# A change to a kernel

A Trainium2 kernel in raw Bass. Each change is traced through the code before it is run; then its result is given, and at the end why.

## The inputs

From the reference program:

~~~python
kernel_name = 'mk_dlrm_tower_d1_rec_r8_1bae0b'
~~~

The reference program's inputs, by name, type and shape:

~~~text
r_dense_features: float32 [512, 128]
ids: int32 [512, 26]
tbl_0: float32 [1250, 128]
tbl_1: float32 [125000, 128]
tbl_2: float32 [12500, 128]
tbl_3: float32 [1000, 128]
tbl_4: float32 [12500, 128]
tbl_5: float32 [12500, 128]
tbl_6: float32 [1000, 128]
tbl_7: float32 [1250, 128]
tbl_8: float32 [1000, 128]
tbl_9: float32 [1250, 128]
tbl_10: float32 [12500, 128]
tbl_11: float32 [1250, 128]
tbl_12: float32 [12500, 128]
tbl_13: float32 [1000, 128]
tbl_14: float32 [12500, 128]
tbl_15: float32 [12500, 128]
tbl_16: float32 [1000, 128]
tbl_17: float32 [12500, 128]
tbl_18: float32 [12500, 128]
tbl_19: float32 [1000, 128]
tbl_20: float32 [1000, 128]
tbl_21: float32 [1000, 128]
tbl_22: float32 [1000, 128]
tbl_23: float32 [1000, 128]
tbl_24: float32 [1000, 128]
tbl_25: float32 [1000, 128]
W_top1: float32 [607, 512]
b_top1: float32 [512]
W_top2: float32 [512, 256]
b_top2: float32 [256]
W_top3: float32 [256, 1]
~~~

## The kernel

This version passes the check below.

~~~python
import numpy as np
import concourse.bass as bass
from concourse import mybir
from contextlib import ExitStack
F32 = mybir.dt.float32
F32R = mybir.dt.float32r
I32 = mybir.dt.int32
ALU = mybir.AluOpType
ACT = mybir.ActivationFunctionType
B, D, NT = 512, 128, 26
ROWS = [1250, 125000, 12500, 1000, 12500, 12500, 1000, 1250, 1000, 1250, 12500, 1250, 12500, 1000,
        12500, 12500, 1000, 12500, 12500, 1000, 1000, 1000, 1000, 1000, 1000, 1000]
N_ONEHOT = 9
SMALL = [f for f in range(NT) if ROWS[f] == 1000]
ONEHOT = SMALL[len(SMALL) - N_ONEHOT:]
GATHERED = [f for f in range(NT) if f not in ONEHOT]
NG = len(GATHERED)
F = NT + 1
SLOTS = [0] + [f + 1 for f in GATHERED + ONEHOT]
TILES = B // 128
CHUNK = 4
CHUNKS = [(c, min(c + CHUNK, NG + 1)) for c in range(0, NG + 1, CHUNK)]
NC_T = len(CHUNKS)
R = 8
GRP = 32
FP = F - 1
PW = 4 * FP
BANKS = GRP // 4
BLOCKS = [(g, min(8, FP - g), FP - g) for g in range(0, FP, 8)]
ZOFF = [sum(n * w for _, n, w in BLOCKS[:i]) for i in range(len(BLOCKS) + 1)]
ZC = -(-ZOFF[-1] // 128)
H1, H2 = 512, 256
N1, N2 = H1 // 128, H2 // 128
def schedule():
    steps, q = [], 0
    for i in range(N_ONEHOT):
        steps += [("onehot", i), ("chunk", q)]
        q += 1
    for t in range(TILES):
        while q < NC_T * (t + 1):
            steps.append(("chunk", q))
            q += 1
        for b in range(BANKS):
            steps.append(("gram", t, b))
            if t > 0 and b % 2 == 0:
                steps.append((["fold", "top1", "top2", "top3"][b // 2], t - 1))
            if t < TILES - 1 and b % 2 == 1 and q < NC_T * (t + 2):
                steps.append(("chunk", q))
                q += 1
        for k in range(len(BLOCKS)):
            steps.append(("turn", t, k))
    return steps + [(s, TILES - 1) for s in ("fold", "top1", "top2", "top3")]
STEPS = schedule()
XG_RING = 7
OH_RING = 10
TAB_RING = 3
def build(nc, tables, onehot_tables, gather_ids, onehot_ids, dense, w1z, w1d, w2, w3, b1, b2, out):
    with ExitStack() as ctx:
        def sb(name, shape, dt=F32):
            return ctx.enter_context(nc.sbuf_tensor(name, shape, dt))
        def sem(name):
            return ctx.enter_context(nc.semaphore(name))
        xh = sb("xh", [128, TILES, GRP, F, 4], F32R)
        xl = sb("xl", [128, TILES, GRP, F, 4], F32R)
        stage = sb("stage", [128, TAB_RING * (R * D + B)])
        tab = [stage[:, i * R * D:(i + 1) * R * D] for i in range(TAB_RING)]
        ids0 = TAB_RING * R * D
        tab_ids = [stage[:, ids0 + i * B:ids0 + (i + 1) * B].bitcast(I32) for i in range(TAB_RING)]
        gcols = GRP * FP * 4
        gram_sb = stage[0:PW, 0:gcols].rearrange("p (c j) -> p c j", j=GRP)
        z = stage[:, gcols:gcols + 128 * ZC]
        zT = stage[:, gcols + 128 * ZC:gcols + 256 * ZC].rearrange("p (c b) -> p c b", b=128)
        th = sb("th", [128, 2, R, D], F32R)
        tl = sb("tl", [128, 2, R, D], F32R)
        oh = sb("oh", [128, OH_RING, B], F32R)
        xg = sb("xg", [128, XG_RING, CHUNK, D])
        dn = sb("dn", [128, TILES, D])
        dnT = sb("dnT", [128, TILES, 128])
        gids = sb("gids", [128, TILES * NG], I32)
        w1z_sb = sb("w1z_sb", [128, ZC, H1])
        w1d_sb = sb("w1d_sb", [128, 2, H1])
        w2_sb = sb("w2_sb", [128, N1, H2])
        small = sb("small", [128, N2 + N1 + N2])
        w3_sb, b1_sb, b2_sb = small[:, 0:N2], small[:, N2:N2 + N1], small[:, N2 + N1:]
        h1 = sb("h1", [128, N1, 128])
        h2 = sb("h2", [128, N2, 128])
        ident = sb("ident", [128, 128])
        rowno = sb("rowno", [128, R])
        y = sb("y", [1, B])
        wide = [ctx.enter_context(nc.psum_tensor(f"wide{i}", [128, 1024], F32)) for i in range(2)]
        flip = ctx.enter_context(nc.psum_tensor("flip", [128, 512], F32))
        prod = [ctx.enter_context(nc.psum_tensor(f"prod{i}", [128, 512], F32)) for i in range(2)]
        mlp = ctx.enter_context(nc.psum_tensor("mlp", [128, 512], F32))
        gids_in, dense_in, w1_in, w2_in, small_in = map(sem, ("gids_in", "dense_in", "w1_in", "w2_in", "small_in"))
        tab_in = [sem(f"tab_in{i}") for i in range(TAB_RING)]
        xg_in = [sem(f"xg_in{i}") for i in range(XG_RING)]
        ident_zero, ident_ready, rowno_ready = sem("ident_zero"), sem("ident_ready"), sem("rowno_ready")
        th_ready, tl_ready, oh_ready = sem("th_ready"), sem("tl_ready"), sem("oh_ready")
        oh_used, oh_out = sem("oh_used"), sem("oh_out")
        flipped, hi_ready, lo_ready = sem("flipped"), sem("hi_ready"), sem("lo_ready")
        prod_done, prod_out_act, prod_out_dve = sem("prod_done"), sem("prod_out_act"), sem("prod_out_dve")
        turned, z_act, z_dve = sem("turned"), sem("z_act"), sem("z_dve")
        z_pad, wd_ready = sem("z_pad"), sem("wd_ready")
        folded, zT_ready = sem("folded"), sem("zT_ready")
        top1_done, h1_ready, top2_done, h2_ready = map(sem, ("top1_done", "h1_ready", "top2_done", "h2_ready"))
        top3_done, y_ready, y_out = sem("top3_done"), sem("y_ready"), sem("y_out")
        def gathers_before(q):
            return sum(CHUNKS[k % NC_T][1] - max(CHUNKS[k % NC_T][0], 1) for k in range(q % XG_RING, q + 1, XG_RING))
        block = ctx.enter_context(nc.Block())
        @block.sync
        def _(sp):
            sp.dma_start(gids[:, :], gather_ids).then_inc(gids_in, 16)
            def load_table(i):
                if i >= TAB_RING:
                    sp.wait_ge(tl_ready, i - TAB_RING + 1)
                    sp.wait_ge(oh_ready, R * (i - TAB_RING + 1))
                sp.dma_start(tab_ids[i % TAB_RING],
                             onehot_ids[i:i + 1, :].to_broadcast((128, B))).then_inc(tab_in[i % TAB_RING], 16)
                sp.dma_start(tab[i % TAB_RING], onehot_tables[i]).then_inc(tab_in[i % TAB_RING], 16)
            load_table(0)
            load_table(1)
            sp.dma_start(dn[:, :, :], dense).then_inc(dense_in, 16)
            load_table(2)
            sp.dma_start(w1d_sb[:, :, :], w1d).then_inc(w1_in, 16)
            sp.dma_start(w1z_sb[:, :, :], w1z).then_inc(w1_in, 16)
            sp.dma_start(w2_sb[:, :, :], w2).then_inc(w2_in, 16)
            sp.dma_start(w3_sb, w3).then_inc(small_in, 16)
            sp.dma_start(b1_sb, b1).then_inc(small_in, 16)
            sp.dma_start(b2_sb, b2).then_inc(small_in, 16)
            for i in range(TAB_RING, N_ONEHOT):
                load_table(i)
            sp.wait_ge(y_ready, TILES)
            sp.dma_start(out, y[:, :]).then_inc(y_out, 16)
            sp.wait_ge(y_out, 16)
        @block.gpsimd
        def _(pool):
            nc.gpsimd.iota(rowno[:, :], [[1, R]], base=0, channel_multiplier=R,
                           allow_small_or_imprecise_dtypes=True).then_inc(rowno_ready, 1)
            nc.gpsimd.memset(ident[:, :], 0.0).then_inc(ident_zero, 1)
            pool.wait_ge(ident_zero, 1)
            nc.gpsimd.affine_select(out=ident[:, :], in_=ident[:, :], compare_op=ALU.not_equal, fill=1.0, base=0,
                                    pattern=[[-1, 128]], channel_multiplier=1).then_inc(ident_ready, 1)
            pool.wait_ge(gids_in, 16)
            for q in range(TILES * NC_T):
                t, (lo, hi) = q // NC_T, CHUNKS[q % NC_T]
                if q >= XG_RING:
                    pool.wait_ge(flipped, q - XG_RING + 1)
                for s in range(max(lo, 1), hi):
                    n = t * NG + s - 1
                    pool.indirect_dma_start(xg[:, q % XG_RING, s - lo, :], None, tables[s - 1],
                                            bass.IndirectOffsetOnAxis(ap=gids[:, n:n + 1], axis=0)
                                            ).then_inc(xg_in[q % XG_RING], 16)
        @block.scalar
        def _(act):
            def table_hi(i):
                act.wait_ge(tab_in[i % TAB_RING], 32 * (i // TAB_RING + 1))
                if i >= 2:
                    act.wait_ge(oh_used, R * (i - 1))
                nc.scalar.copy(th[:, i % 2, :, :], tab[i % TAB_RING].rearrange("p (r d) -> p r d", d=D)
                               ).then_inc(th_ready, 1)
            table_hi(0)
            for step in STEPS:
                kind, t = step[0], step[1]
                if kind == "onehot":
                    if t + 1 < N_ONEHOT:
                        table_hi(t + 1)
                    act.wait_ge(oh_used, R * (t + 1))
                    slot = NG + 1 + t
                    src = wide[t % 2]
                    nc.scalar.copy(xh[:, :, :, slot, :].rearrange("p t j s -> p (t j) s"),
                                   src[:, 0:B].rearrange("p (j s) -> p j s", s=4))
                    nc.scalar.copy(xl[:, :, :, slot, :].rearrange("p t j s -> p (t j) s"),
                                   src[:, B:2 * B].rearrange("p (j s) -> p j s", s=4)).then_inc(oh_out, 1)
                elif kind == "chunk":
                    q, tile, (lo, hi) = t, t // NC_T, CHUNKS[t % NC_T]
                    act.wait_ge(flipped, q + 1)
                    if lo == 0:
                        nc.scalar.copy(dnT[:, tile, :], flip[:, 0:128])
                    nc.scalar.copy(xh[:, tile, :, lo:hi, :].rearrange("p j f s -> p f j s"),
                                   flip[:, 0:128 * (hi - lo)].rearrange("p (f j s) -> p f j s", j=GRP, s=4)).then_inc(hi_ready, 1)
                elif kind == "gram" and step[2] % 2:
                    b = step[2]
                    act.wait_ge(prod_done, BANKS * t + b + 1)
                    if t: act.wait_ge(turned, len(BLOCKS) * t)
                    nc.scalar.copy(gram_sb[:, :, 4 * b:4 * b + 4],
                                   prod[b % 2][0:PW, 0:4 * PW].rearrange("p (j c) -> p c j", j=4)
                                   ).then_inc(prod_out_act, 1)
                elif kind == "turn":
                    k = step[2]
                    g0, n, w = BLOCKS[k]
                    act.wait_ge(turned, len(BLOCKS) * t + k + 1)
                    if t:
                        act.wait_ge(folded, t)
                    else:
                        act.wait_ge(z_pad, 1)
                    for s in (0, 1):
                        last = nc.scalar.copy(
                            z[32 * s:32 * s + 32, ZOFF[k]:ZOFF[k + 1]].rearrange("p (g f) -> p g f", f=w),
                            wide[k % 2][32 * s:32 * s + 32, 0:128 * n].rearrange("p (g c) -> p g c", c=128)
                            [:, :, 4 * g0 + s:PW:4])
                    last.then_inc(z_act, 1)
                elif kind == "fold":
                    act.wait_ge(folded, t + 1)
                    nc.scalar.copy(zT, mlp[:, 0:128 * ZC].rearrange("p (c b) -> p c b", b=128)).then_inc(zT_ready, 1)
                elif kind == "top1":
                    act.wait_ge(top1_done, t + 1)
                    act.wait_ge(small_in, 48)
                    for n in range(N1):
                        last = nc.scalar.activation(h1[:, n, :], mlp[:, 128 * n:128 * n + 128], ACT.Relu,
                                                    bias=b1_sb[:, n:n + 1])
                    last.then_inc(h1_ready, 1)
                elif kind == "top2":
                    act.wait_ge(top2_done, t + 1)
                    for m in range(N2):
                        last = nc.scalar.activation(h2[:, m, :], mlp[:, 128 * m:128 * m + 128], ACT.Relu,
                                                    bias=b2_sb[:, m:m + 1])
                    last.then_inc(h2_ready, 1)
                elif kind == "top3":
                    act.wait_ge(top3_done, t + 1)
                    nc.scalar.copy(y[:, 128 * t:128 * t + 128], mlp[0:1, 0:128]).then_inc(y_ready, 1)
        @block.vector
        def _(dve):
            def build_onehot(i):
                place = i % TAB_RING
                dve.wait_ge(th_ready, i + 1)
                if i >= 2:
                    dve.wait_ge(oh_used, R * (i - 1))
                nc.vector.tensor_tensor(tl[:, i % 2, :, :], tab[place].rearrange("p (r d) -> p r d", d=D),
                                        th[:, i % 2, :, :].bitcast(F32), ALU.subtract).then_inc(tl_ready, 1)
                for j in range(R):
                    n = R * i + j
                    if n >= OH_RING:
                        dve.wait_ge(oh_used, n - OH_RING + 1)
                    nc.vector.tensor_scalar(oh[:, n % OH_RING, :], tab_ids[place], rowno[:, j:j + 1], None,
                                            ALU.is_equal).then_inc(oh_ready, 1)
            dve.wait_ge(rowno_ready, 1)
            build_onehot(0)
            for step in STEPS:
                kind, t = step[0], step[1]
                if kind == "onehot":
                    if t + 1 < N_ONEHOT:
                        build_onehot(t + 1)
                elif kind == "chunk":
                    q, tile, (lo, hi) = t, t // NC_T, CHUNKS[t % NC_T]
                    dve.wait_ge(hi_ready, q + 1)
                    nc.vector.tensor_tensor(xl[:, tile, :, lo:hi, :].rearrange("p j f s -> p f j s"),
                                            flip[:, 0:128 * (hi - lo)].rearrange("p (f j s) -> p f j s", j=GRP, s=4),
                                            xh[:, tile, :, lo:hi, :].rearrange("p j f s -> p f j s").bitcast(F32),
                                            ALU.subtract).then_inc(lo_ready, 1)
                    if q == N_ONEHOT:
                        dve.wait_ge(w1_in, 32)
                        nc.vector.tensor_tensor(w1d_sb[:, 0, :], w1d_sb[:, 0, :], w1d_sb[:, 1, :], ALU.add
                                                ).then_inc(wd_ready, 1)
                        dve.wait_ge(oh_used, R * N_ONEHOT)
                        nc.vector.memset(z[:, ZOFF[-1]:128 * ZC], 0.0).then_inc(z_pad, 1)
                elif kind == "gram" and step[2] % 2 == 0:
                    b = step[2]
                    dve.wait_ge(prod_done, BANKS * t + b + 1)
                    if t: dve.wait_ge(turned, len(BLOCKS) * t)
                    nc.vector.tensor_copy(gram_sb[:, :, 4 * b:4 * b + 4],
                                          prod[b % 2][0:PW, 0:4 * PW].rearrange("p (j c) -> p c j", j=4)
                                          ).then_inc(prod_out_dve, 1)
                elif kind == "turn":
                    k = step[2]
                    g0, n, w = BLOCKS[k]
                    dve.wait_ge(turned, len(BLOCKS) * t + k + 1)
                    if t:
                        dve.wait_ge(folded, t)
                    for s in (2, 3):
                        last = nc.vector.tensor_copy(
                            z[32 * s:32 * s + 32, ZOFF[k]:ZOFF[k + 1]].rearrange("p (g f) -> p g f", f=w),
                            wide[k % 2][32 * s:32 * s + 32, 0:128 * n].rearrange("p (g c) -> p g c", c=128)
                            [:, :, 4 * g0 + s:PW:4])
                    last.then_inc(z_dve, 1)
        @block.tensor
        def _(pe):
            pe.wait_ge(ident_ready, 1)
            for step in STEPS:
                kind, t = step[0], step[1]
                if kind == "onehot":
                    pe.wait_ge(tl_ready, t + 1)
                    if t >= 2:
                        pe.wait_ge(oh_out, t - 1)
                    acc = wide[t % 2]
                    for j in range(R):
                        n = R * t + j
                        pe.wait_ge(oh_ready, n + 1)
                        nc.tensor.matmul(acc[:, 0:B], th[:, t % 2, j, :], oh[:, n % OH_RING, :],
                                         start=(j == 0), stop=(j == R - 1))
                        nc.tensor.matmul(acc[:, B:2 * B], tl[:, t % 2, j, :], oh[:, n % OH_RING, :],
                                         start=(j == 0), stop=(j == R - 1)).then_inc(oh_used, 1)
                elif kind == "chunk":
                    q, tile, (lo, hi) = t, t // NC_T, CHUNKS[t % NC_T]
                    pe.wait_ge(xg_in[q % XG_RING], 16 * gathers_before(q))
                    if q == 0:
                        pe.wait_ge(dense_in, 16)
                    if q >= 1:
                        pe.wait_ge(lo_ready, q)
                    for s in range(lo, hi):
                        src = dn[:, tile, :] if s == 0 else xg[:, q % XG_RING, s - lo, :]
                        last = nc.tensor.transpose(flip[:, 128 * (s - lo):128 * (s - lo) + 128], src, ident[:, :])
                    last.then_inc(flipped, 1)
                elif kind == "gram":
                    b = step[2]
                    if b == 0:
                        pe.wait_ge(lo_ready, NC_T * (t + 1))
                        pe.wait_ge(oh_out, N_ONEHOT)
                    if BANKS * t + b >= 2:
                        pe.wait_ge(prod_out_act if b % 2 else prod_out_dve, (BANKS * t + b) // 2)
                    for j in range(4 * b, 4 * b + 4):
                        dst = prod[b % 2][0:PW, PW * (j % 4):PW * (j % 4) + PW]
                        sth, stl = (x[:, t, j, 1:F, :].rearrange("p f s -> p (f s)") for x in (xh, xl))
                        mvh, mvl = (x[:, t, j, 0:FP, :].rearrange("p f s -> p (f s)") for x in (xh, xl))
                        nc.tensor.matmul(dst, sth, mvh, start=True, stop=False)
                        nc.tensor.matmul(dst, sth, mvl, start=False, stop=False)
                        last = nc.tensor.matmul(dst, stl, mvh, start=False, stop=True)
                    last.then_inc(prod_done, 1)
                elif kind == "turn":
                    k = step[2]
                    n0 = len(BLOCKS) * t + k
                    if k == 0:
                        pe.wait_ge(prod_out_act, BANKS // 2 * (t + 1))
                        pe.wait_ge(prod_out_dve, BANKS // 2 * (t + 1))
                    if n0 >= 2:
                        pe.wait_ge(z_act, n0 - 1)
                        pe.wait_ge(z_dve, n0 - 1)
                    g0, n, w = BLOCKS[k]
                    for g in range(n):
                        last = nc.tensor.transpose(wide[k % 2][:, 128 * g:128 * g + PW],
                                                   gram_sb[:, 4 * (g0 + g):4 * (g0 + g) + 4, :].rearrange("p s j -> p (s j)"),
                                                   ident[0:PW, 0:PW])
                    last.then_inc(turned, 1)
                elif kind == "fold":
                    pe.wait_ge(z_act, len(BLOCKS) * (t + 1))
                    pe.wait_ge(z_dve, len(BLOCKS) * (t + 1))
                    if t:
                        pe.wait_ge(y_ready, t)
                    for c in range(ZC):
                        last = nc.tensor.transpose(mlp[:, 128 * c:128 * c + 128], z[:, 128 * c:128 * c + 128],
                                                   ident[:, :])
                    last.then_inc(folded, 1)
                elif kind == "top1":
                    pe.wait_ge(zT_ready, t + 1)
                    if t == 0:
                        pe.wait_ge(w1_in, 32)
                        pe.wait_ge(wd_ready, 1)
                    for n in range(N1):
                        dst = mlp[:, 128 * n:128 * n + 128]
                        nc.tensor.matmul(dst, w1d_sb[:, 0, 128 * n:128 * n + 128],
                                         dnT[:, t, :].rearrange("p (j s) -> p s j", s=4), start=True, stop=False)
                        for c in range(ZC):
                            last = nc.tensor.matmul(dst, w1z_sb[:, c, 128 * n:128 * n + 128], zT[:, c, :],
                                                    start=False, stop=(c == ZC - 1))
                    last.then_inc(top1_done, 1)
                elif kind == "top2":
                    pe.wait_ge(h1_ready, t + 1)
                    if t == 0:
                        pe.wait_ge(w2_in, 16)
                    for m in range(N2):
                        for n in range(N1):
                            last = nc.tensor.matmul(mlp[:, 128 * m:128 * m + 128], w2_sb[:, n, 128 * m:128 * m + 128],
                                                    h1[:, n, :], start=(n == 0), stop=(n == N1 - 1))
                    last.then_inc(top2_done, 1)
                elif kind == "top3":
                    pe.wait_ge(h2_ready, t + 1)
                    if t == 0:
                        pe.wait_ge(small_in, 48)
                    for m in range(N2):
                        last = nc.tensor.matmul(mlp[0:1, 0:128], w3_sb[:, m:m + 1], h2[:, m, :],
                                                start=(m == 0), stop=(m == N2 - 1))
                    last.then_inc(top3_done, 1)
def pair_rows():
    i0, i1 = np.triu_indices(F, k=1)
    row = {(a, b): D + n for n, (a, b) in enumerate(zip(i0.tolist(), i1.tolist()))}
    rows = []
    for g0, n, w in BLOCKS:
        for g in range(g0, g0 + n):
            for f in range(g0 + 1, F):
                pair = (min(SLOTS[g], SLOTS[f]), max(SLOTS[g], SLOTS[f]))
                rows.append(row[pair] if f > g else -1)
    return np.array(rows + [-1] * (128 * ZC - len(rows)))
def kernel(**inputs):
    import concourse.bacc as _bacc
    from concourse import mybir as _mybir
    from concourse.bass_utils import run_bass_kernel_spmd as _run
    a = {n: np.asarray(v) for n, v in inputs.items()}
    ids = a["ids"].reshape(TILES, 4, GRP, NT).transpose(0, 2, 1, 3).reshape(TILES, 128, NT)
    dense = a["r_dense_features"].reshape(TILES, 4, GRP, D).transpose(2, 1, 0, 3).reshape(128, TILES, D)
    one = np.zeros((N_ONEHOT, 128 * R, D), np.float32)
    for i, f in enumerate(ONEHOT):
        one[i, :ROWS[f]] = a[f"tbl_{f}"]
    W1 = a["W_top1"]
    rows = pair_rows()
    w1z = np.zeros((128 * ZC, H1), np.float32)
    w1z[rows >= 0] = W1[rows[rows >= 0]]
    arrays = {f"table_{f}": a[f"tbl_{f}"] for f in GATHERED}
    arrays["onehot_tables"] = one.reshape(N_ONEHOT, 128, R * D)
    arrays["gather_ids"] = ids[:, :, GATHERED].transpose(1, 0, 2).reshape(128, TILES * NG)
    arrays["onehot_ids"] = ids[:, :, ONEHOT].transpose(2, 0, 1).reshape(N_ONEHOT, B)
    arrays["dense"] = dense
    arrays["w1z"] = w1z.reshape(ZC, 128, H1).transpose(1, 0, 2)
    arrays["w1d"] = np.stack([W1[:D], W1[-D:]], axis=1)
    arrays["w2"] = a["W_top2"].reshape(N1, 128, H2).transpose(1, 0, 2)
    arrays["w3"] = a["W_top3"].reshape(N2, 128).T
    arrays["b1"] = a["b_top1"].reshape(N1, 128).T
    arrays["b2"] = a["b_top2"].reshape(N2, 128).T
    arrays = {n: np.ascontiguousarray(v) for n, v in arrays.items()}
    nc = _bacc.Bacc("TRN2", target_bir_lowering=False, num_devices=1)
    ap = {n: nc.dram_tensor(n, v.shape, _mybir.dt.from_np(v.dtype), kind="ExternalInput").ap()
          for n, v in arrays.items()}
    out = nc.dram_tensor("out", (1, B), _mybir.dt.float32, kind="ExternalOutput").ap()
    build(nc, [ap[f"table_{f}"] for f in GATHERED], *(ap[n] for n in (
        "onehot_tables", "gather_ids", "onehot_ids", "dense", "w1z", "w1d", "w2", "w3", "b1", "b2")), out)
    r = _run(nc, [arrays], core_ids=[0])
    return r.results[0]["out"].reshape(B, 1)
~~~

## The check

Each version is built for the chip and then run in the instruction-level simulator with its race detector on. The run must end, and the outputs must be finite and agree with the reference within bounds. A version can fail by a data race, a semaphore race, a deadlock, NaN or inf, wrong values, a read of memory that it has not written, or a refusal by the build. The simulator fills memory that was never written with NaN and refuses most reads of bytes that still belong to an earlier tile. The race detector takes semaphore waits and drains, with what follows from them, as order. Queue order serves between TensorE's matmuls and transposes, except in the row-tile case below; on another engine it does not order a compute instruction's write after an earlier compute instruction's read, whatever the distance. It also counts as data races, when nothing orders them, two engines on one PSUM bank and 32-partition quadrant, reads included; two matmuls from different row tiles of one tiling mode into one bank and quadrant; and two Pool instructions in which different Q7 cores both read or both write the same 16 partitions, the cores being counted from each operand's start partition. A wait on an engine's compute instruction covers its earlier compute instructions. Most reads of SBUF or PSUM bytes last written under another tensor's name are refused, padding included.

## Change 1, to the kernel above

~~~diff
--- before.py
+++ after.py
@@ -10,7 +10,7 @@
 B, D, NT = 512, 128, 26
 ROWS = [1250, 125000, 12500, 1000, 12500, 12500, 1000, 1250, 1000, 1250, 12500, 1250, 12500, 1000,
         12500, 12500, 1000, 12500, 12500, 1000, 1000, 1000, 1000, 1000, 1000, 1000]
-N_ONEHOT = 9
+N_ONEHOT = 8
 SMALL = [f for f in range(NT) if ROWS[f] == 1000]
 ONEHOT = SMALL[len(SMALL) - N_ONEHOT:]
 GATHERED = [f for f in range(NT) if f not in ONEHOT]
@@ -26,7 +26,7 @@
 FP = F - 1
 PW = 4 * FP
 BANKS = GRP // 4
-BLOCKS = [(g, min(8, FP - g), FP - g) for g in range(0, FP, 8)]
+BLOCKS = [(g, n, FP - g) for g, n in [(0, 2), (2, 2)] + [(g, min(4, FP - g)) for g in range(4, FP, 4)]]
 ZOFF = [sum(n * w for _, n, w in BLOCKS[:i]) for i in range(len(BLOCKS) + 1)]
 ZC = -(-ZOFF[-1] // 128)
 H1, H2 = 512, 256
@@ -40,43 +40,44 @@
         while q < NC_T * (t + 1):
             steps.append(("chunk", q))
             q += 1
+        rest = [[] for _ in range(BANKS)]
+        if t:
+            half = len(BLOCKS) // 4
+            rest = [[("turn", t - 1, k) for k in range(half * i, half * (i + 1))] for i in range(4)]
+            rest += [[(s, t - 1)] for s in ("fold", "top1", "top2", "top3")]
         for b in range(BANKS):
             steps.append(("gram", t, b))
-            if t > 0 and b % 2 == 0:
-                steps.append((["fold", "top1", "top2", "top3"][b // 2], t - 1))
+            steps += rest[b]
             if t < TILES - 1 and b % 2 == 1 and q < NC_T * (t + 2):
                 steps.append(("chunk", q))
                 q += 1
-        for k in range(len(BLOCKS)):
-            steps.append(("turn", t, k))
+    steps += [("turn", TILES - 1, k) for k in range(len(BLOCKS))]
     return steps + [(s, TILES - 1) for s in ("fold", "top1", "top2", "top3")]
 STEPS = schedule()
-XG_RING = 7
-OH_RING = 10
+FLIPS = {step: n + 1 for n, step in enumerate(x for x in STEPS if x[0] in ("chunk", "fold"))}
+XG_RING = 10
+OH_RING = 16
 TAB_RING = 3
 def build(nc, tables, onehot_tables, gather_ids, onehot_ids, dense, w1z, w1d, w2, w3, b1, b2, out):
     with ExitStack() as ctx:
         def sb(name, shape, dt=F32):
             return ctx.enter_context(nc.sbuf_tensor(name, shape, dt))
+        def bank(name):
+            return ctx.enter_context(nc.psum_tensor(name, [128, 512], F32))
         def sem(name):
             return ctx.enter_context(nc.semaphore(name))
-        xh = sb("xh", [128, TILES, GRP, F, 4], F32R)
-        xl = sb("xl", [128, TILES, GRP, F, 4], F32R)
-        stage = sb("stage", [128, TAB_RING * (R * D + B)])
-        tab = [stage[:, i * R * D:(i + 1) * R * D] for i in range(TAB_RING)]
-        ids0 = TAB_RING * R * D
-        tab_ids = [stage[:, ids0 + i * B:ids0 + (i + 1) * B].bitcast(I32) for i in range(TAB_RING)]
-        gcols = GRP * FP * 4
-        gram_sb = stage[0:PW, 0:gcols].rearrange("p (c j) -> p c j", j=GRP)
-        z = stage[:, gcols:gcols + 128 * ZC]
-        zT = stage[:, gcols + 128 * ZC:gcols + 256 * ZC].rearrange("p (c b) -> p c b", b=128)
+        xT = sb("xT", [128, TILES, GRP, F, 4])
+        tab = sb("tab", [128, TAB_RING, R, D])
+        tab_ids = sb("tab_ids", [128, TAB_RING, B], I32)
         th = sb("th", [128, 2, R, D], F32R)
         tl = sb("tl", [128, 2, R, D], F32R)
         oh = sb("oh", [128, OH_RING, B], F32R)
         xg = sb("xg", [128, XG_RING, CHUNK, D])
         dn = sb("dn", [128, TILES, D])
-        dnT = sb("dnT", [128, TILES, 128])
         gids = sb("gids", [128, TILES * NG], I32)
+        gram_sb = sb("gram_sb", [PW, 2, 4 * FP, GRP])
+        z = sb("z", [128, 128 * ZC])
+        zT = sb("zT", [128, ZC, 128])
         w1z_sb = sb("w1z_sb", [128, ZC, H1])
         w1d_sb = sb("w1d_sb", [128, 2, H1])
         w2_sb = sb("w2_sb", [128, N1, H2])
@@ -87,48 +88,53 @@
         ident = sb("ident", [128, 128])
         rowno = sb("rowno", [128, R])
         y = sb("y", [1, B])
-        wide = [ctx.enter_context(nc.psum_tensor(f"wide{i}", [128, 1024], F32)) for i in range(2)]
-        flip = ctx.enter_context(nc.psum_tensor("flip", [128, 512], F32))
-        prod = [ctx.enter_context(nc.psum_tensor(f"prod{i}", [128, 512], F32)) for i in range(2)]
-        mlp = ctx.enter_context(nc.psum_tensor("mlp", [128, 512], F32))
+        wide = [bank(f"wide{i}") for i in range(4)]
+        flip = [bank(f"flip{i}") for i in range(2)]
+        prod = [bank(f"prod{i}") for i in range(2)]
         gids_in, dense_in, w1_in, w2_in, small_in = map(sem, ("gids_in", "dense_in", "w1_in", "w2_in", "small_in"))
         tab_in = [sem(f"tab_in{i}") for i in range(TAB_RING)]
         xg_in = [sem(f"xg_in{i}") for i in range(XG_RING)]
         ident_zero, ident_ready, rowno_ready = sem("ident_zero"), sem("ident_ready"), sem("rowno_ready")
         th_ready, tl_ready, oh_ready = sem("th_ready"), sem("tl_ready"), sem("oh_ready")
         oh_used, oh_out = sem("oh_used"), sem("oh_out")
-        flipped, hi_ready, lo_ready = sem("flipped"), sem("hi_ready"), sem("lo_ready")
+        flipped, flip_out = sem("flipped"), sem("flip_out")
         prod_done, prod_out_act, prod_out_dve = sem("prod_done"), sem("prod_out_act"), sem("prod_out_dve")
         turned, z_act, z_dve = sem("turned"), sem("z_act"), sem("z_dve")
-        z_pad, wd_ready = sem("z_pad"), sem("wd_ready")
-        folded, zT_ready = sem("folded"), sem("zT_ready")
-        top1_done, h1_ready, top2_done, h2_ready = map(sem, ("top1_done", "h1_ready", "top2_done", "h2_ready"))
+        wd_ready = sem("wd_ready")
+        top1_done, h1_act, h1_dve = sem("top1_done"), sem("h1_act"), sem("h1_dve")
+        top2_done, h2_act, h2_dve = sem("top2_done"), sem("h2_act"), sem("h2_dve")
         top3_done, y_ready, y_out = sem("top3_done"), sem("y_ready"), sem("y_out")
-        def gathers_before(q):
+        def gathers_through(q):
             return sum(CHUNKS[k % NC_T][1] - max(CHUNKS[k % NC_T][0], 1) for k in range(q % XG_RING, q + 1, XG_RING))
+        def quadrant_copy(copy, k, s):
+            g0, n, w = BLOCKS[k]
+            rows = slice(32 * s, 32 * s + 32)
+            return copy(z[rows, ZOFF[k]:ZOFF[k + 1]].rearrange("p (g f) -> p g f", f=w),
+                        wide[k % 4][rows, 0:128 * n].rearrange("p (g c) -> p g c", c=128)[:, :, 4 * g0 + s:PW:4])
         block = ctx.enter_context(nc.Block())
         @block.sync
         def _(sp):
-            sp.dma_start(gids[:, :], gather_ids).then_inc(gids_in, 16)
             def load_table(i):
                 if i >= TAB_RING:
                     sp.wait_ge(tl_ready, i - TAB_RING + 1)
                     sp.wait_ge(oh_ready, R * (i - TAB_RING + 1))
-                sp.dma_start(tab_ids[i % TAB_RING],
+                sp.dma_start(tab[:, i % TAB_RING, :, :], onehot_tables[i]).then_inc(tab_in[i % TAB_RING], 16)
+                sp.dma_start(tab_ids[:, i % TAB_RING, :],
                              onehot_ids[i:i + 1, :].to_broadcast((128, B))).then_inc(tab_in[i % TAB_RING], 16)
-                sp.dma_start(tab[i % TAB_RING], onehot_tables[i]).then_inc(tab_in[i % TAB_RING], 16)
             load_table(0)
+            sp.dma_start(gids[:, :], gather_ids).then_inc(gids_in, 16)
             load_table(1)
             sp.dma_start(dn[:, :, :], dense).then_inc(dense_in, 16)
             load_table(2)
             sp.dma_start(w1d_sb[:, :, :], w1d).then_inc(w1_in, 16)
-            sp.dma_start(w1z_sb[:, :, :], w1z).then_inc(w1_in, 16)
-            sp.dma_start(w2_sb[:, :, :], w2).then_inc(w2_in, 16)
-            sp.dma_start(w3_sb, w3).then_inc(small_in, 16)
-            sp.dma_start(b1_sb, b1).then_inc(small_in, 16)
-            sp.dma_start(b2_sb, b2).then_inc(small_in, 16)
             for i in range(TAB_RING, N_ONEHOT):
                 load_table(i)
+                if i == TAB_RING:
+                    sp.dma_start(w1z_sb[:, :, :], w1z).then_inc(w1_in, 16)
+                    sp.dma_start(w2_sb[:, :, :], w2).then_inc(w2_in, 16)
+                    sp.dma_start(w3_sb, w3).then_inc(small_in, 16)
+                    sp.dma_start(b1_sb, b1).then_inc(small_in, 16)
+                    sp.dma_start(b2_sb, b2).then_inc(small_in, 16)
             sp.wait_ge(y_ready, TILES)
             sp.dma_start(out, y[:, :]).then_inc(y_out, 16)
             sp.wait_ge(y_out, 16)
@@ -144,7 +150,7 @@
             for q in range(TILES * NC_T):
                 t, (lo, hi) = q // NC_T, CHUNKS[q % NC_T]
                 if q >= XG_RING:
-                    pool.wait_ge(flipped, q - XG_RING + 1)
+                    pool.wait_ge(flipped, FLIPS["chunk", q - XG_RING])
                 for s in range(max(lo, 1), hi):
                     n = t * NG + s - 1
                     pool.indirect_dma_start(xg[:, q % XG_RING, s - lo, :], None, tables[s - 1],
@@ -156,8 +162,7 @@
                 act.wait_ge(tab_in[i % TAB_RING], 32 * (i // TAB_RING + 1))
                 if i >= 2:
                     act.wait_ge(oh_used, R * (i - 1))
-                nc.scalar.copy(th[:, i % 2, :, :], tab[i % TAB_RING].rearrange("p (r d) -> p r d", d=D)
-                               ).then_inc(th_ready, 1)
+                nc.scalar.copy(th[:, i % 2, :, :], tab[:, i % TAB_RING, :, :]).then_inc(th_ready, 1)
             table_hi(0)
             for step in STEPS:
                 kind, t = step[0], step[1]
@@ -165,74 +170,62 @@
                     if t + 1 < N_ONEHOT:
                         table_hi(t + 1)
                     act.wait_ge(oh_used, R * (t + 1))
-                    slot = NG + 1 + t
-                    src = wide[t % 2]
-                    nc.scalar.copy(xh[:, :, :, slot, :].rearrange("p t j s -> p (t j) s"),
-                                   src[:, 0:B].rearrange("p (j s) -> p j s", s=4))
-                    nc.scalar.copy(xl[:, :, :, slot, :].rearrange("p t j s -> p (t j) s"),
-                                   src[:, B:2 * B].rearrange("p (j s) -> p j s", s=4)).then_inc(oh_out, 1)
+                    nc.scalar.copy(xT[:, :, :, NG + 1 + t, :].rearrange("p t j s -> p (t j) s"),
+                                   wide[t % 4][:, 0:B].rearrange("p (j s) -> p j s", s=4)).then_inc(oh_out, 1)
                 elif kind == "chunk":
-                    q, tile, (lo, hi) = t, t // NC_T, CHUNKS[t % NC_T]
-                    act.wait_ge(flipped, q + 1)
-                    if lo == 0:
-                        nc.scalar.copy(dnT[:, tile, :], flip[:, 0:128])
-                    nc.scalar.copy(xh[:, tile, :, lo:hi, :].rearrange("p j f s -> p f j s"),
-                                   flip[:, 0:128 * (hi - lo)].rearrange("p (f j s) -> p f j s", j=GRP, s=4)).then_inc(hi_ready, 1)
+                    tile, (lo, hi) = t // NC_T, CHUNKS[t % NC_T]
+                    act.wait_ge(flipped, FLIPS[step])
+                    nc.scalar.copy(xT[:, tile, :, lo:hi, :].rearrange("p j f s -> p f j s"),
+                                   flip[FLIPS[step] % 2][:, 0:128 * (hi - lo)].rearrange("p (f j s) -> p f j s", j=GRP, s=4)
+                                   ).then_inc(flip_out, 1)
                 elif kind == "gram" and step[2] % 2:
                     b = step[2]
                     act.wait_ge(prod_done, BANKS * t + b + 1)
-                    if t: act.wait_ge(turned, len(BLOCKS) * t)
-                    nc.scalar.copy(gram_sb[:, :, 4 * b:4 * b + 4],
+                    if t >= 2:
+                        act.wait_ge(turned, len(BLOCKS) * (t - 1))
+                    nc.scalar.copy(gram_sb[:, t % 2, :, 4 * b:4 * b + 4],
                                    prod[b % 2][0:PW, 0:4 * PW].rearrange("p (j c) -> p c j", j=4)
                                    ).then_inc(prod_out_act, 1)
                 elif kind == "turn":
                     k = step[2]
-                    g0, n, w = BLOCKS[k]
                     act.wait_ge(turned, len(BLOCKS) * t + k + 1)
                     if t:
-                        act.wait_ge(folded, t)
-                    else:
-                        act.wait_ge(z_pad, 1)
-                    for s in (0, 1):
-                        last = nc.scalar.copy(
-                            z[32 * s:32 * s + 32, ZOFF[k]:ZOFF[k + 1]].rearrange("p (g f) -> p g f", f=w),
-                            wide[k % 2][32 * s:32 * s + 32, 0:128 * n].rearrange("p (g c) -> p g c", c=128)
-                            [:, :, 4 * g0 + s:PW:4])
-                    last.then_inc(z_act, 1)
+                        act.wait_ge(flipped, FLIPS["fold", t - 1])
+                    quadrant_copy(nc.scalar.copy, k, 0)
+                    quadrant_copy(nc.scalar.copy, k, 1).then_inc(z_act, 1)
                 elif kind == "fold":
-                    act.wait_ge(folded, t + 1)
-                    nc.scalar.copy(zT, mlp[:, 0:128 * ZC].rearrange("p (c b) -> p c b", b=128)).then_inc(zT_ready, 1)
+                    act.wait_ge(flipped, FLIPS[step])
+                    nc.scalar.copy(zT[:, :, :],
+                                   flip[FLIPS[step] % 2][:, 0:128 * ZC].rearrange("p (c b) -> p c b", b=128)
+                                   ).then_inc(flip_out, 1)
                 elif kind == "top1":
-                    act.wait_ge(top1_done, t + 1)
-                    act.wait_ge(small_in, 48)
-                    for n in range(N1):
-                        last = nc.scalar.activation(h1[:, n, :], mlp[:, 128 * n:128 * n + 128], ACT.Relu,
-                                                    bias=b1_sb[:, n:n + 1])
-                    last.then_inc(h1_ready, 1)
+                    if t == 0:
+                        act.wait_ge(small_in, 48)
+                    for n in range(0, N1, 2):
+                        act.wait_ge(top1_done, N1 * t + n + 1)
+                        nc.scalar.activation(h1[:, n, :], wide[n][:, 0:128], ACT.Relu,
+                                             bias=b1_sb[:, n:n + 1]).then_inc(h1_act, 1)
                 elif kind == "top2":
-                    act.wait_ge(top2_done, t + 1)
-                    for m in range(N2):
-                        last = nc.scalar.activation(h2[:, m, :], mlp[:, 128 * m:128 * m + 128], ACT.Relu,
-                                                    bias=b2_sb[:, m:m + 1])
-                    last.then_inc(h2_ready, 1)
+                    act.wait_ge(top2_done, N2 * t + 1)
+                    nc.scalar.activation(h2[:, 0, :], wide[0][:, 0:128], ACT.Relu, bias=b2_sb[:, 0:1]
+                                         ).then_inc(h2_act, 1)
                 elif kind == "top3":
                     act.wait_ge(top3_done, t + 1)
-                    nc.scalar.copy(y[:, 128 * t:128 * t + 128], mlp[0:1, 0:128]).then_inc(y_ready, 1)
+                    nc.scalar.copy(y[:, 128 * t:128 * t + 128], wide[2][0:1, 0:128]).then_inc(y_ready, 1)
         @block.vector
         def _(dve):
             def build_onehot(i):
-                place = i % TAB_RING
                 dve.wait_ge(th_ready, i + 1)
                 if i >= 2:
                     dve.wait_ge(oh_used, R * (i - 1))
-                nc.vector.tensor_tensor(tl[:, i % 2, :, :], tab[place].rearrange("p (r d) -> p r d", d=D),
+                nc.vector.tensor_tensor(tl[:, i % 2, :, :], tab[:, i % TAB_RING, :, :],
                                         th[:, i % 2, :, :].bitcast(F32), ALU.subtract).then_inc(tl_ready, 1)
                 for j in range(R):
                     n = R * i + j
                     if n >= OH_RING:
                         dve.wait_ge(oh_used, n - OH_RING + 1)
-                    nc.vector.tensor_scalar(oh[:, n % OH_RING, :], tab_ids[place], rowno[:, j:j + 1], None,
-                                            ALU.is_equal).then_inc(oh_ready, 1)
+                    nc.vector.tensor_scalar(oh[:, n % OH_RING, :], tab_ids[:, i % TAB_RING, :], rowno[:, j:j + 1],
+                                            None, ALU.is_equal).then_inc(oh_ready, 1)
             dve.wait_ge(rowno_ready, 1)
             build_onehot(0)
             for step in STEPS:
@@ -240,38 +233,36 @@
                 if kind == "onehot":
                     if t + 1 < N_ONEHOT:
                         build_onehot(t + 1)
-                elif kind == "chunk":
-                    q, tile, (lo, hi) = t, t // NC_T, CHUNKS[t % NC_T]
-                    dve.wait_ge(hi_ready, q + 1)
-                    nc.vector.tensor_tensor(xl[:, tile, :, lo:hi, :].rearrange("p j f s -> p f j s"),
-                                            flip[:, 0:128 * (hi - lo)].rearrange("p (f j s) -> p f j s", j=GRP, s=4),
-                                            xh[:, tile, :, lo:hi, :].rearrange("p j f s -> p f j s").bitcast(F32),
-                                            ALU.subtract).then_inc(lo_ready, 1)
-                    if q == N_ONEHOT:
+                    else:
                         dve.wait_ge(w1_in, 32)
                         nc.vector.tensor_tensor(w1d_sb[:, 0, :], w1d_sb[:, 0, :], w1d_sb[:, 1, :], ALU.add
                                                 ).then_inc(wd_ready, 1)
-                        dve.wait_ge(oh_used, R * N_ONEHOT)
-                        nc.vector.memset(z[:, ZOFF[-1]:128 * ZC], 0.0).then_inc(z_pad, 1)
                 elif kind == "gram" and step[2] % 2 == 0:
                     b = step[2]
                     dve.wait_ge(prod_done, BANKS * t + b + 1)
-                    if t: dve.wait_ge(turned, len(BLOCKS) * t)
-                    nc.vector.tensor_copy(gram_sb[:, :, 4 * b:4 * b + 4],
+                    if t >= 2:
+                        dve.wait_ge(turned, len(BLOCKS) * (t - 1))
+                    nc.vector.tensor_copy(gram_sb[:, t % 2, :, 4 * b:4 * b + 4],
                                           prod[b % 2][0:PW, 0:4 * PW].rearrange("p (j c) -> p c j", j=4)
                                           ).then_inc(prod_out_dve, 1)
                 elif kind == "turn":
                     k = step[2]
-                    g0, n, w = BLOCKS[k]
                     dve.wait_ge(turned, len(BLOCKS) * t + k + 1)
                     if t:
-                        dve.wait_ge(folded, t)
-                    for s in (2, 3):
-                        last = nc.vector.tensor_copy(
-                            z[32 * s:32 * s + 32, ZOFF[k]:ZOFF[k + 1]].rearrange("p (g f) -> p g f", f=w),
-                            wide[k % 2][32 * s:32 * s + 32, 0:128 * n].rearrange("p (g c) -> p g c", c=128)
-                            [:, :, 4 * g0 + s:PW:4])
-                    last.then_inc(z_dve, 1)
+                        dve.wait_ge(flipped, FLIPS["fold", t - 1])
+                    quadrant_copy(nc.vector.tensor_copy, k, 2)
+                    quadrant_copy(nc.vector.tensor_copy, k, 3).then_inc(z_dve, 1)
+                elif kind == "top1":
+                    if t == 0:
+                        dve.wait_ge(small_in, 48)
+                    for n in range(1, N1, 2):
+                        dve.wait_ge(top1_done, N1 * t + n + 1)
+                        nc.vector.tensor_scalar(h1[:, n, :], wide[n][:, 0:128], b1_sb[:, n:n + 1], 0.0,
+                                                ALU.add, ALU.max).then_inc(h1_dve, 1)
+                elif kind == "top2":
+                    dve.wait_ge(top2_done, N2 * t + 2)
+                    nc.vector.tensor_scalar(h2[:, 1, :], wide[1][:, 0:128], b2_sb[:, 1:2], 0.0,
+                                            ALU.add, ALU.max).then_inc(h2_dve, 1)
         @block.tensor
         def _(pe):
             pe.wait_ge(ident_ready, 1)
@@ -279,94 +270,95 @@
                 kind, t = step[0], step[1]
                 if kind == "onehot":
                     pe.wait_ge(tl_ready, t + 1)
-                    if t >= 2:
-                        pe.wait_ge(oh_out, t - 1)
-                    acc = wide[t % 2]
+                    if t >= 4:
+                        pe.wait_ge(oh_out, t - 3)
+                    acc = wide[t % 4][:, 0:B]
                     for j in range(R):
                         n = R * t + j
                         pe.wait_ge(oh_ready, n + 1)
-                        nc.tensor.matmul(acc[:, 0:B], th[:, t % 2, j, :], oh[:, n % OH_RING, :],
-                                         start=(j == 0), stop=(j == R - 1))
-                        nc.tensor.matmul(acc[:, B:2 * B], tl[:, t % 2, j, :], oh[:, n % OH_RING, :],
-                                         start=(j == 0), stop=(j == R - 1)).then_inc(oh_used, 1)
+                        nc.tensor.matmul(acc, th[:, t % 2, j, :], oh[:, n % OH_RING, :], start=(j == 0), stop=False)
+                        nc.tensor.matmul(acc, tl[:, t % 2, j, :], oh[:, n % OH_RING, :], start=False,
+                                         stop=(j == R - 1)).then_inc(oh_used, 1)
                 elif kind == "chunk":
-                    q, tile, (lo, hi) = t, t // NC_T, CHUNKS[t % NC_T]
-                    pe.wait_ge(xg_in[q % XG_RING], 16 * gathers_before(q))
-                    if q == 0:
+                    tile, (lo, hi) = t // NC_T, CHUNKS[t % NC_T]
+                    pe.wait_ge(xg_in[t % XG_RING], 16 * gathers_through(t))
+                    if t == 0:
                         pe.wait_ge(dense_in, 16)
-                    if q >= 1:
-                        pe.wait_ge(lo_ready, q)
+                    if FLIPS[step] > 2:
+                        pe.wait_ge(flip_out, FLIPS[step] - 2)
                     for s in range(lo, hi):
-                        src = dn[:, tile, :] if s == 0 else xg[:, q % XG_RING, s - lo, :]
-                        last = nc.tensor.transpose(flip[:, 128 * (s - lo):128 * (s - lo) + 128], src, ident[:, :])
+                        src = dn[:, tile, :] if s == 0 else xg[:, t % XG_RING, s - lo, :]
+                        last = nc.tensor.transpose(flip[FLIPS[step] % 2][:, 128 * (s - lo):128 * (s - lo) + 128], src,
+                                                   ident[:, :])
                     last.then_inc(flipped, 1)
                 elif kind == "gram":
                     b = step[2]
                     if b == 0:
-                        pe.wait_ge(lo_ready, NC_T * (t + 1))
+                        pe.wait_ge(flip_out, FLIPS["chunk", NC_T * (t + 1) - 1])
                         pe.wait_ge(oh_out, N_ONEHOT)
                     if BANKS * t + b >= 2:
                         pe.wait_ge(prod_out_act if b % 2 else prod_out_dve, (BANKS * t + b) // 2)
                     for j in range(4 * b, 4 * b + 4):
-                        dst = prod[b % 2][0:PW, PW * (j % 4):PW * (j % 4) + PW]
-                        sth, stl = (x[:, t, j, 1:F, :].rearrange("p f s -> p (f s)") for x in (xh, xl))
-                        mvh, mvl = (x[:, t, j, 0:FP, :].rearrange("p f s -> p (f s)") for x in (xh, xl))
-                        nc.tensor.matmul(dst, sth, mvh, start=True, stop=False)
-                        nc.tensor.matmul(dst, sth, mvl, start=False, stop=False)
-                        last = nc.tensor.matmul(dst, stl, mvh, start=False, stop=True)
+                        last = nc.tensor.matmul(prod[b % 2][0:PW, PW * (j % 4):PW * (j % 4) + PW],
+                                                xT[:, t, j, 1:F, :].rearrange("p f s -> p (f s)"),
+                                                xT[:, t, j, 0:FP, :].rearrange("p f s -> p (f s)"),
+                                                start=True, stop=True)
                     last.then_inc(prod_done, 1)
                 elif kind == "turn":
                     k = step[2]
                     n0 = len(BLOCKS) * t + k
+                    if k == 0 and t:
+                        pe.wait_ge(y_ready, t)
                     if k == 0:
                         pe.wait_ge(prod_out_act, BANKS // 2 * (t + 1))
                         pe.wait_ge(prod_out_dve, BANKS // 2 * (t + 1))
-                    if n0 >= 2:
-                        pe.wait_ge(z_act, n0 - 1)
-                        pe.wait_ge(z_dve, n0 - 1)
+                    if n0 >= 4:
+                        pe.wait_ge(z_act, n0 - 3)
+                        pe.wait_ge(z_dve, n0 - 3)
                     g0, n, w = BLOCKS[k]
                     for g in range(n):
-                        last = nc.tensor.transpose(wide[k % 2][:, 128 * g:128 * g + PW],
-                                                   gram_sb[:, 4 * (g0 + g):4 * (g0 + g) + 4, :].rearrange("p s j -> p (s j)"),
-                                                   ident[0:PW, 0:PW])
+                        last = nc.tensor.transpose(
+                            wide[k % 4][:, 128 * g:128 * g + PW],
+                            gram_sb[:, t % 2, 4 * (g0 + g):4 * (g0 + g) + 4, :].rearrange("p s j -> p (s j)"),
+                            ident[0:PW, 0:PW])
                     last.then_inc(turned, 1)
                 elif kind == "fold":
                     pe.wait_ge(z_act, len(BLOCKS) * (t + 1))
                     pe.wait_ge(z_dve, len(BLOCKS) * (t + 1))
-                    if t:
-                        pe.wait_ge(y_ready, t)
+                    pe.wait_ge(flip_out, FLIPS[step] - 2)
                     for c in range(ZC):
-                        last = nc.tensor.transpose(mlp[:, 128 * c:128 * c + 128], z[:, 128 * c:128 * c + 128],
-                                                   ident[:, :])
-                    last.then_inc(folded, 1)
+                        last = nc.tensor.transpose(flip[FLIPS[step] % 2][:, 128 * c:128 * c + 128],
+                                                   z[:, 128 * c:128 * c + 128], ident[:, :])
+                    last.then_inc(flipped, 1)
                 elif kind == "top1":
-                    pe.wait_ge(zT_ready, t + 1)
                     if t == 0:
                         pe.wait_ge(w1_in, 32)
                         pe.wait_ge(wd_ready, 1)
                     for n in range(N1):
-                        dst = mlp[:, 128 * n:128 * n + 128]
-                        nc.tensor.matmul(dst, w1d_sb[:, 0, 128 * n:128 * n + 128],
-                                         dnT[:, t, :].rearrange("p (j s) -> p s j", s=4), start=True, stop=False)
+                        nc.tensor.matmul(wide[n][:, 0:128], w1d_sb[:, 0, 128 * n:128 * n + 128],
+                                         xT[:, t, :, 0, :].rearrange("p j s -> p s j"), start=True, stop=False)
+                    pe.wait_ge(flip_out, FLIPS["fold", t])
+                    for n in range(N1):
                         for c in range(ZC):
-                            last = nc.tensor.matmul(dst, w1z_sb[:, c, 128 * n:128 * n + 128], zT[:, c, :],
-                                                    start=False, stop=(c == ZC - 1))
-                    last.then_inc(top1_done, 1)
+                            last = nc.tensor.matmul(wide[n][:, 0:128], w1z_sb[:, c, 128 * n:128 * n + 128],
+                                                    zT[:, c, :], start=False, stop=(c == ZC - 1))
+                        last.then_inc(top1_done, 1)
                 elif kind == "top2":
-                    pe.wait_ge(h1_ready, t + 1)
+                    pe.wait_ge(h1_act, N1 // 2 * (t + 1))
+                    pe.wait_ge(h1_dve, N1 // 2 * (t + 1))
                     if t == 0:
                         pe.wait_ge(w2_in, 16)
                     for m in range(N2):
                         for n in range(N1):
-                            last = nc.tensor.matmul(mlp[:, 128 * m:128 * m + 128], w2_sb[:, n, 128 * m:128 * m + 128],
+                            last = nc.tensor.matmul(wide[m][:, 0:128], w2_sb[:, n, 128 * m:128 * m + 128],
                                                     h1[:, n, :], start=(n == 0), stop=(n == N1 - 1))
-                    last.then_inc(top2_done, 1)
+                        last.then_inc(top2_done, 1)
                 elif kind == "top3":
-                    pe.wait_ge(h2_ready, t + 1)
                     if t == 0:
                         pe.wait_ge(small_in, 48)
                     for m in range(N2):
-                        last = nc.tensor.matmul(mlp[0:1, 0:128], w3_sb[:, m:m + 1], h2[:, m, :],
+                        pe.wait_ge(h2_dve if m else h2_act, t + 1)
+                        last = nc.tensor.matmul(wide[2][0:1, 0:128], w3_sb[:, m:m + 1], h2[:, m, :],
                                                 start=(m == 0), stop=(m == N2 - 1))
                     last.then_inc(top3_done, 1)
 def pair_rows():
~~~

### Trace

1. The diff, hunk by hunk.
- `N_ONEHOT` 9 to 8: NG becomes 18, CHUNKS (0,4),(4,8),(8,12),(12,16),(16,19), NC_T 5.
- `BLOCKS`: eight blocks; ZOFF and ZC follow.
- `schedule`: turns of tile t-1 move among the grams of tile t; new `FLIPS`; XG_RING 10, OH_RING 16.
- Allocation: `xh`, `xl`, `dnT`, `stage` go; `xT` (F32), `tab`, `tab_ids`, two-slot `gram_sb`, `z`, `zT` are tensors of their own. PSUM: four `wide`, two `flip`, two `prod`. `z_pad`, `folded`, `zT_ready`, `hi_ready`, `lo_ready` go; `flip_out` and the act/dve pairs for h1, h2 come.
- SP: load order.
- Pool: `flipped` wait through `FLIPS`.
- ACT: single copies into `xT`, new waits, half of top1 and top2.
- DVE: chunk branch and the `z` memset removed, `w1d_sb` add moved, top1 and top2 added.
- PE: one-hot into one bank, plain fp32 gram, fold into `flip`, MLP into `wide`.

2. Does the removed memset leave unwritten columns in `z`? Old blocks: 208+144+80+4 = 436 of 512, so padding was needed. New (g,n,w): (0,2,26), (2,2,24), (4,4,22), (8,4,18), (12,4,14), (16,4,10), (20,4,6), (24,2,2). Sizes 52, 48, 88, 72, 56, 40, 24, 4; ZOFF ends at 384, ZC = 3, 128*3 = 384. `quadrant_copy` writes all eight ranges on quadrants 0..3. The slice `4*g0+s:PW:4` has 26-g0 = w elements and stays below column 104, so the unwritten columns 104..127 of each group are not read in a turn. No padding exists. The `z_pad` wait went with the memset; it also guarded the `stage` aliasing, which is gone.

3. Space and shapes. SBUF per partition in KiB: xT 54, tab 12, tab_ids 6, th+tl 16, oh 32, xg 20, dn 2, gram_sb 26, z+zT 3, w1z 6, w1d 4, w2 4, h1+h2 3, ident and y 2.5, small items under 1: about 191, against about 208 usable. PSUM is 4+2+2 = 8 banks. A turn writes at most 128*3+104 = 488 columns, a fold 384, a chunk 512. The table load changes shape: the destination `tab[:, i % TAB_RING, :, :]` is [128, 8, 128], the source `onehot_tables[i]` is [128, 1024]. Element count and order agree and both rows are contiguous; the Trainium skill does not say how the builder treats differing ranks, so this stays open.

4. Schedule with numbers. Chunks 0..7 alternate with one-hots 0..7, flips 1..8. Tile 0: chunks 8, 9 after grams 1, 3 (flips 9, 10). Tile 1: two turns after each of grams 0..3; chunk 10 (11), chunk 11 (12), fold 0 after gram 4 (13), top1 and chunk 12 (14) after gram 5, top2, then top3 and chunk 13 (15). Tile 2 opens with chunk 14 (16), then 15 (17), 16 (18), fold 1 (19), 17 (20), 18 (21). Tile 3: chunk 19 (22), fold 2 (23); fold 3 is 24. `flipped` and `flip_out` both count in this order, from PE and ACT alone. Flip n waits `flip_out >= n-2`, the ACT read of the same bank, and ACT is the only reader.

5. Can Pool deadlock? Chunk q waits for the flip of chunk q-10, earlier in PE order: chunk 10 needs flip 1, chunk 19 needs flip 10. `gathers_through(10)` = 3+3 = 6, so 96 on `xg_in[0]`; the second batch is issued only after PE consumed the first. Largest `n` is 3*18+17 = 71 < 72.

6. SP and `wd_ready`. DVE waits `w1_in >= 32` at one-hot step 7. The second `w1_in` DMA follows `load_table(3)`, which needs `tl_ready >= 1` and `oh_ready >= 8`, both from `build_onehot(0)`. No cycle forms. The `tab_in` waits are full counts of 32, and `small_in` is awaited at 48 on ACT, DVE and PE.

7. One-hot accumulation. One group of 16 matmuls per bank, `start` on the first only. One-hot 4 reuses `wide[0]` after `oh_out >= 1`. ACT reads after `oh_used >= 8(t+1)`. The `oh` slot n%16 waits `oh_used >= n-15`. Gram 0 waits `oh_out >= 8`, which precedes every turn into `wide`.

8. Gram. `xT` tile t is complete at `flip_out >= FLIPS["chunk", 5t+4]`: 5, 10, 16, 22, together with `oh_out >= 8` for the one-hot slots. Each matmul is a closed group. `gram_sb` slot t%2: tile 2 writes slot 0 after `turned >= 8`, all turns of tile 0; tile 3 after 16. Turns of tile t wait both `prod_out` counts at 4(t+1). Turns of tile 0 read slot 0 while tile 1 fills slot 1. Both operands are F32, as in the MLP matmuls.

9. Turns and `wide`. n0 >= 4 waits `z_act`, `z_dve >= n0-3`, the readers of turn n0-4, same bank. ACT reads quadrants 0, 1 and DVE 2, 3, which the Trainium skill, "PSUM — Partial Sum Buffer", allows at once in one bank. Is turn (t,0) ordered after the MLP reads of tile t-1? `y_ready >= t` covers ACT's `wide[2]` read and its earlier h1, h2 reads. DVE's reads of `wide[1]`, `wide[3]` are covered by PE's waits on `h1_dve` in top2 and `h2_dve` in top3. top3 of t-1 sits after gram (t,7), before turn (t,0) after gram (t+1,0), so the wait is reachable. Writes to `z` wait `flipped >= FLIPS["fold", t-1]`, the PE read.

10. top1. The fold waits `z_act`, `z_dve >= 8(t+1)`, so all turn reads of `wide` end before top1 writes. Four groups are open, each in its own bank, so no `start` clears another. `top1_done` rises per bank: ACT reads `wide[0]` at 4t+1 while PE writes `wide[1]`; DVE reads `wide[1]` at 4t+2, `wide[3]` at 4t+4. The moving operand `xT[:, t, :, 0, :]` as (s, j) gives column 32s+j, matching the partition order of `z`; it was written by chunk 5t. Is `zT` overwritten early? ACT's fold t+1 follows `flipped` of that fold, a PE instruction after top1 t, and such a wait covers PE's earlier instructions.

11. top2 and top3. top2 waits `h1_act`, `h1_dve >= 2(t+1)` before writing `wide[0]`, `wide[1]`; top3 writes `wide[2]`, whose ACT read the same wait covers. `top2_done` 2t+1 releases ACT on `wide[0]`, 2t+2 DVE on `wide[1]`. h1 and h2 rewrites wait on later PE instructions than their readers. The DVE relu has one PSUM input, an SBUF pointer scalar and an immediate; add then max equals the activation.

12. Same-engine PSUM and values. In `prod` and `flip`, ACT and DVE never share a bank and quadrant: `prod[1]`/`prod[0]` split by parity, `flip` ACT only. `pair_rows` uses the new `BLOCKS`, 384 rows, with -1 rows zero-weighted against finite values. hi+lo summed in PSUM restores the table row.

13. Forecast. No fault was found. The riskiest new access is the reuse of `wide` by turns after the MLP of the previous tile, closed by `pe.wait_ge(y_ready, t)` together with the `h1_dve` and `h2_dve` waits. The dropped memset is closed by ZOFF[-1] = 384. The open point is the rank mismatch of the table DMA. The version is expected to pass.

Verdict before the run: it passes the check (chance of passing: 82 in 100).

### Result

The version passed the check.

## Why change 1 passed

A near version failed with a data race:

~~~text
PsumBankConflict: PSUM bank conflict (core 0): Activation READ(mlp) and the earlier PE WRITE(mlp) both use PSUM bank 7, partitions 0-31, and nothing orders them: the earlier instruction is PE instruction #275 and engine Activation is only synchronized with PE instructions through #266.
Prior Instruction I-1338 :  PE Matmult out=[dt.float32@mlp_set+384:[[512, 128], [1, 128]]] in=[dt.float32@zT_set+256:[[384, 128], [1, 128]], dt.float32@w1z_sb_set+1408:[[1536, 128], [1, 128]]] start_tensor_calc=False stop_tensor_calc=True tile_size=(128, 128) tile_position=(0, 0)  update:S[top1_done]++1
[cut]
~~~

From that version to this one (the hunks that bear on the fault; 10 others are left out):

~~~diff
--- before.py
+++ after.py
@@ -191,11 +191,12 @@
                     act.wait_ge(turned, len(BLOCKS) * t + k + 1)
                     if t:
-                        act.wait_ge(folded, t)
+                        act.wait_ge(flipped, FLIPS["fold", t - 1])
                     quadrant_copy(nc.scalar.copy, k, 0)
                     quadrant_copy(nc.scalar.copy, k, 1).then_inc(z_act, 1)
                 elif kind == "fold":
-                    act.wait_ge(folded, t + 1)
-                    nc.scalar.copy(zT[:, :, :], flip[:, 0:128 * ZC].rearrange("p (c b) -> p c b", b=128)
-                                   ).then_inc(zT_ready, 1)
+                    act.wait_ge(flipped, FLIPS[step])
+                    nc.scalar.copy(zT[:, :, :],
+                                   flip[FLIPS[step] % 2][:, 0:128 * ZC].rearrange("p (c b) -> p c b", b=128)
+                                   ).then_inc(flip_out, 1)
                 elif kind == "top1":
                     if t == 0:
@@ -249,5 +250,5 @@
                     dve.wait_ge(turned, len(BLOCKS) * t + k + 1)
                     if t:
-                        dve.wait_ge(folded, t)
+                        dve.wait_ge(flipped, FLIPS["fold", t - 1])
                     quadrant_copy(nc.vector.tensor_copy, k, 2)
                     quadrant_copy(nc.vector.tensor_copy, k, 3).then_inc(z_dve, 1)
@@ -310,4 +308,6 @@
                     k = step[2]
                     n0 = len(BLOCKS) * t + k
+                    if k == 0 and t:
+                        pe.wait_ge(y_ready, t)
                     if k == 0:
                         pe.wait_ge(prod_out_act, BANKS // 2 * (t + 1))
@@ -326,26 +326,21 @@
                     pe.wait_ge(z_act, len(BLOCKS) * (t + 1))
                     pe.wait_ge(z_dve, len(BLOCKS) * (t + 1))
-                    pe.wait_ge(flip_out, chunks)
+                    pe.wait_ge(flip_out, FLIPS[step] - 2)
                     for c in range(ZC):
-                        last = nc.tensor.transpose(flip[:, 128 * c:128 * c + 128], z[:, 128 * c:128 * c + 128],
-                                                   ident[:, :])
-                    last.then_inc(folded, 1)
-                    folds += 1
+                        last = nc.tensor.transpose(flip[FLIPS[step] % 2][:, 128 * c:128 * c + 128],
+                                                   z[:, 128 * c:128 * c + 128], ident[:, :])
+                    last.then_inc(flipped, 1)
                 elif kind == "top1":
                     if t == 0:
                         pe.wait_ge(w1_in, 32)
                         pe.wait_ge(wd_ready, 1)
-                    else:
-                        pe.wait_ge(y_ready, t)
                     for n in range(N1):
-                        nc.tensor.matmul(mlp[:, 128 * n:128 * n + 128], w1d_sb[:, 0, 128 * n:128 * n + 128],
-                                         xT[:, t, :, 0, :].rearrange("p j s -> p s j"),
-                                         start=(n == 0), stop=False, skip_group_check=True)
-                    pe.wait_ge(zT_ready, t + 1)
+                        nc.tensor.matmul(wide[n][:, 0:128], w1d_sb[:, 0, 128 * n:128 * n + 128],
+                                         xT[:, t, :, 0, :].rearrange("p j s -> p s j"), start=True, stop=False)
+                    pe.wait_ge(flip_out, FLIPS["fold", t])
                     for n in range(N1):
                         for c in range(ZC):
-                            last = nc.tensor.matmul(mlp[:, 128 * n:128 * n + 128],
-                                                    w1z_sb[:, c, 128 * n:128 * n + 128], zT[:, c, :],
-                                                    start=False, stop=(c == ZC - 1), skip_group_check=True)
+                            last = nc.tensor.matmul(wide[n][:, 0:128], w1z_sb[:, c, 128 * n:128 * n + 128],
+                                                    zT[:, c, :], start=False, stop=(c == ZC - 1))
                         last.then_inc(top1_done, 1)
                 elif kind == "top2":
~~~

The weakest place is top1, where `top1_done` rises once per 128-column output, so ACT and DVE start reading while PE is still writing the later outputs. The deciding rule is in the check's statement and in the Trainium skill, "PSUM — Partial Sum Buffer": two engines must not use one bank and quadrant at once, even at different columns.

The near version put all four outputs in one bank, `mlp[:, 128 * n:128 * n + 128]`. Its message names an Activation read of `mlp` against PE write I-1338, at offset 384 (n = 3) and updating `top1_done`. The read is likely the n = 0 relu: it is synchronized through #266, and #275 lies nine matmuls later, three outputs of ZC = 3 matmuls. The skill and the message agree. The original kernel also shared `mlp`, protected by one `last.then_inc(top1_done, 1)` after the whole loop.

This version gives each output its own bank, `wide[n][:, 0:128]`. `act.wait_ge(top1_done, N1 * t + n + 1)` and the matching DVE wait then cover every top1 write to the bank being read. Reuse of `wide` by the next turns is held by `pe.wait_ge(y_ready, t)` together with the `h1_dve` and `h2_dve` waits. The chip was not run.

The trace in hindsight. Step 10 decided it: four banks, `top1_done` per bank, ACT on `wide[0]` at 4t+1 while PE writes `wide[1]`. Steps 9 and 11 closed the reuse of `wide` by turns, top2 and top3, and step 2 closed the dropped memset; its sum recounts to 384 = 128*3. The flip numbers of step 4 (folds 13, 19, 23, 24) and of step 8 (5, 10, 16, 22) recount the same. The one doubt left open, in step 3, rested on builder behaviour not printed: the table DMA from [128, 1024] into [128, 8, 128]. The result settles that the build accepts it and that the simulated values agree.

To carry over. When a change moves a completion increment from after a whole matmul loop to after each output, check that each output released early has a PSUM bank (or quadrant) of its own, since disjoint columns of one bank still conflict. When a bank is then shared with another stage, find the wait that covers every earlier reader of it.
